# A change to a kernel

A Trainium2 kernel in Tile for eight cores. Each change is traced through the code before it is run; then its result is given, and at the end why.

## The inputs

From the reference program:

~~~python
kernel_name = 'mk_conv_seq_d2_conv_nchw192_8c7def'
~~~

The reference program's inputs, by name, type and shape, before any split over the cores:

~~~text
x: bfloat16 [16, 192, 56, 56]
L0_conv_norm1_g: bfloat16 [192]
L0_conv_norm1_b: bfloat16 [192]
L0_conv_qkv_w: bfloat16 [192, 576]
L0_conv_qkv_b: bfloat16 [576]
L0_conv_proj_w: bfloat16 [192, 192]
L0_conv_proj_b: bfloat16 [192]
L0_conv_rel_bias: bfloat16 [169, 6]
L0_conv_norm2_g: bfloat16 [192]
L0_conv_norm2_b: bfloat16 [192]
L0_conv_fc1_w: bfloat16 [192, 768]
L0_conv_fc1_b: bfloat16 [768]
L0_conv_fc2_w: bfloat16 [768, 192]
L0_conv_fc2_b: bfloat16 [192]
L1_conv_w1: bfloat16 [48, 192]
L1_conv_gamma: bfloat16 [48]
L1_conv_beta: bfloat16 [48]
L1_conv_running_mean: bfloat16 [48]
L1_conv_running_var: bfloat16 [48]
L1_conv_w2: bfloat16 [1728, 48]
L1_conv_b2: bfloat16 [1728]
L1_conv_bias: bfloat16 [192]
~~~

## The kernel

This version passes the check below.

~~~python
from contextlib import ExitStack
import ml_dtypes
import numpy as np
from concourse import bass, mybir
from concourse.libnrt import (
    PhysicalAddress,
    get_dma_mask_from_physical,
    logical_to_physical_core_id,
)
F32 = mybir.dt.float32
BF16 = mybir.dt.bfloat16
AF = mybir.ActivationFunctionType
ALU = mybir.AluOpType
AX = mybir.AxisListType
C = 192
NT = 392
HW = 3136
NEG = -1.0e30
NSS = 8
XB = 4
SBUF0 = 6
SCALE = 32 ** -0.5
PAY = 3 + 84
LO, HI, FULL = slice(0, 64), slice(64, 128), slice(0, 128)
HALF = (LO, HI)
def input_shard_spec():
    return {}
def dap(t, offset, dims):
    return bass.AP(tensor=t.tensor if isinstance(t, bass.AP) else t, offset=offset, ap=[list(d) for d in dims])
def masks():
    out = np.zeros((128, 2, 8, 49), np.float32)
    last = np.array([0, 0, 0, 0, 1, 1, 1])
    row = np.repeat(last, 7)
    col = np.tile(last, 7)
    for half in range(2):
        q = slice(64 * half, 64 * half + 49)
        out[q, 0, 7] = np.where(col[:, None] != col[None, :], NEG, 0.0)
        for w in range(8):
            out[q, 1, w] = np.where(row[:, None] != row[None, :], NEG, 0.0)
    return out[:, :, [0, 4, 1, 5, 2, 6, 3, 7]]
class Body:
    def __init__(self, tc, ins, outs):
        self.tc = tc
        self.nc = tc.nc
        self.ins = ins
        self.outs = outs
        self.st = {}
    def setup(self, ctx):
        tc, nc, ins = self.tc, self.nc, self.ins
        ent = ctx.enter_context
        self.wp = wp = ent(tc.sbuf_pool(name="wp", bufs=1))
        self.psG = ent(tc.psum_pool(name="psG", bufs=4))
        self.psS = ent(tc.psum_pool(name="psS", bufs=4))
        self.xp = ent(tc.sbuf_pool(name="xp", bufs=XB))
        self.r4 = ent(tc.sbuf_pool(name="r4", bufs=4))
        self.wk = ent(tc.sbuf_pool(name="wk", bufs=2))
        self.w1p = ent(tc.sbuf_pool(name="w1p", bufs=2))
        self.ownp = ent(tc.sbuf_pool(name="ownp", bufs=2))
        sctx = ExitStack()
        sp = sctx.enter_context(tc.sbuf_pool(name="setup", bufs=1))
        cst = np.zeros((128, 512), np.float32)
        cst[:, 0:128] = np.eye(128)
        cst[0:64, 128:192] = 1.0
        cst[64:128, 192:256] = 1.0
        cst[:49, 256:305] = np.eye(49)[::-1]
        cst[0, 320:322] = 1.0
        flg = np.zeros((8, 128), np.float32)
        flg[7] = 1.0
        cstd = nc.inline_tensor(cst.astype(ml_dtypes.bfloat16))
        flgd = nc.inline_tensor(flg)
        mskd = nc.inline_tensor(masks().reshape(128, -1))
        def row(tile_ap, key, eng):
            eng.dma_start(out=tile_ap, in_=dap(ins[key], 0, [[192, 1], [64, 3], [0, 2], [1, 64]]))
        vnames = ("L0_conv_norm1_b", "L0_conv_norm2_g", "L0_conv_norm2_b", "L0_conv_proj_b", "L0_conv_fc2_b", "L1_conv_bias")
        va = sp.tile([1, 3, 2, 64], BF16, name="va")
        vt = sp.tile([6, 3, 2, 64], BF16, name="vt")
        csb = wp.tile([128, 512], BF16, name="csb")
        wq = sp.tile([128, 3, 576], BF16, name="wq")
        wf1 = sp.tile([128, 3, 768], BF16, name="wf1")
        wsrc = lambda key, cols: dap(ins[key], 0, [[cols, 64], [64 * cols, 3], [1, cols]])
        row(va[:], "L0_conv_norm1_g", nc.sync)
        nc.scalar.dma_start(out=csb[:], in_=cstd[:, :])
        nc.sync.dma_start(out=wq[LO], in_=wsrc("L0_conv_qkv_w", 576))
        nc.scalar.dma_start(out=wq[HI], in_=wsrc("L0_conv_qkv_w", 576))
        for i, k in enumerate(vnames):
            row(vt[i : i + 1], k, nc.gpsimd)
        self.pid = nc.sync.partition_id()
        self.load(0)
        qbr = sp.tile([1, 576], BF16, name="qbr")
        nc.scalar.dma_start(out=qbr[:], in_=dap(ins["L0_conv_qkv_b"], 0, [[576, 1], [1, 576]]))
        tk = sp.tile([49, 7, 7, 6], BF16, name="tk")
        for r in range(7):
            nc.gpsimd.dma_start(
                out=tk[7 * r : 7 * r + 7].rearrange("p a b h -> p a (b h)"),
                in_=dap(ins["L0_conv_rel_bias"], 78 * r, [[6, 7], [78, 7], [1, 42]]),
            )
        self.load(1)
        self.flag = wp.tile([128, 1], F32, name="flag")
        nc.sync.dma_start(out=self.flag[:], in_=flgd[bass.ds(self.pid, 1), :].rearrange("o p -> p o"))
        msk = sp.tile([128, 2, 8, 49], F32, name="msk")
        nc.sync.dma_start(out=msk[:].rearrange("p v w k -> p (v w k)"), in_=mskd[:, :])
        self.wpj = wp.tile([96, 2, 192], BF16, name="wpj")
        nc.sync.dma_start(out=self.wpj[:], in_=dap(ins["L0_conv_proj_w"], 0, [[192, 96], [96 * 192, 2], [1, 192]]))
        self.load(2)
        for h in range(2):
            nc.sync.dma_start(out=wf1[HALF[h]], in_=wsrc("L0_conv_fc1_w", 768))
        f1r = sp.tile([1, 768], BF16, name="f1r")
        nc.sync.dma_start(out=f1r[:], in_=dap(ins["L0_conv_fc1_b"], 0, [[768, 1], [1, 768]]))
        self.wf2 = wp.tile([128, 6, 192], BF16, name="wf2")
        nc.sync.dma_start(out=self.wf2[:], in_=dap(ins["L0_conv_fc2_w"], 0, [[192, 128], [128 * 192, 6], [1, 192]]))
        w1b = sp.tile([48, 192], BF16, name="w1b")
        nc.sync.dma_start(out=w1b[:], in_=ins["L1_conv_w1"][:, :])
        w2b = sp.tile([128, 3, 4, 48], BF16, name="w2b")
        b2t = sp.tile([128, 3, 4], BF16, name="b2t")
        for h in range(2):
            nc.sync.dma_start(
                out=w2b[64 * h : 64 * h + 64].rearrange("p c t r -> p c (t r)"),
                in_=dap(ins["L1_conv_w2"], 0, [[432, 64], [432 * 64, 3], [1, 192]]),
            )
            nc.sync.dma_start(out=b2t[64 * h : 64 * h + 64], in_=dap(ins["L1_conv_b2"], 0, [[9, 64], [576, 3], [1, 4]]))
        bnr = sp.tile([4, 48], BF16, name="bnr")
        for i, k in enumerate(("gamma", "beta", "running_mean", "running_var")):
            nc.sync.dma_start(out=bnr[i : i + 1], in_=dap(ins["L1_conv_" + k], 0, [[48, 1], [1, 48]]))
        for t in range(3, min(XB, NSS)):
            self.load(t)
        self.csb = csb
        self.ident = csb[:, 0:128]
        self.ones = csb[:, 128:256]
        J = csb[0:49, 256:305]
        one1 = csb[0:1, 320:321]
        self.eps = wp.tile([128, 1], F32, name="eps")
        nc.vector.memset(self.eps[:], 1e-5)
        self.qt = [wp.tile([128, 8, 64], BF16, name=f"qt{i}") for i in range(6)]
        self.y1 = [wp.tile([128, 4, 3, 2, 64], BF16, name=f"y1_{i}") for i in range(2)]
        self.P = [wp.tile([128, 3, 4, 128], BF16, name=f"P_{i}") for i in range(2)]
        self.cv = [wp.tile([128, 3, 9, 57], BF16, name=f"cv{i}") for i in range(3)]
        self.pl2 = [wp.tile([128, 3, 2], F32, name=f"pl2_{i}") for i in range(2)]
        self.t4 = [wp.tile([49, 2, 2], BF16, name=f"t4_{i}") for i in range(2)]
        for t in self.y1:
            nc.gpsimd.memset(t[:].rearrange("p w c a k -> p (w c a) k")[:, :, 49:64], 0.0)
        for t in self.qt:
            nc.vector.memset(t[:, :, 49:64], 0.0)
        va_ps = self.psG.tile([128, 1024], BF16, name="psG")
        for ch in range(3):
            nc.tensor.transpose(va_ps[:, 2 * ch : 2 * ch + 1], va[:, ch].rearrange("p a b -> p (a b)"), one1)
        g1 = wp.tile([128, 3, 1], F32, name="g1")
        nc.vector.tensor_copy(g1[:], va_ps[:, 0:6].rearrange("p (c v) -> p c v", c=3)[:, :, 0:1])
        def fold(w, g, cols, name):
            gw = wp.tile([128, 3, cols], BF16, name="gw" + name)
            n = cols // 2
            for ch in range(3):
                nc.vector.tensor_scalar(gw[:, ch], w[:, ch], g(ch), None, ALU.mult)
            for h in range(2):
                m = self.bG()
                for ch in range(3):
                    nc.tensor.matmul(m[:, 0:n], self.ones, gw[:, ch, h * n : h * n + n], start=ch == 0, stop=ch == 2)
                for ch in range(3):
                    nc.vector.scalar_tensor_tensor(
                        gw[:, ch, h * n : h * n + n], m[:, 0:n], -1.0 / C, gw[:, ch, h * n : h * n + n], ALU.mult, ALU.add
                    )
            return gw
        with tc.high_priority():
            self.A0(0, nc.vector)
        self.wqk = fold(wq, lambda ch: g1[:, ch], 576, "q")
        def bmm(out, w, c0, n, vi, row):
            for ch in range(3):
                nc.tensor.matmul(out, w[0:64, ch, c0 : c0 + n], vecb[0:64, ch, vi : vi + 1], start=ch == 0, stop=False)
            nc.tensor.matmul(out, row[0:1, c0 : c0 + n], one1, start=False, stop=True)
        vps = self.psG.tile([128, 1024], BF16, name="psG")
        for ch in range(3):
            nc.tensor.transpose(vps[:, 8 * ch : 8 * ch + 6], vt[:, ch].rearrange("p a b -> p (a b)"), csb[0:6, 0:6])
        vv = vps[:, 0:24].rearrange("p (c v) -> p c v", c=3)[:, :, 0:6]
        vecb = wp.tile([128, 3, 6], BF16, name="vecb")
        vecf = wp.tile([128, 3, 6], F32, name="vecf")
        nc.vector.tensor_copy(vecb[:], vv)
        nc.vector.tensor_copy(vecf[:], vv)
        self.f2b = vecf[:, :, 4]
        self.cb = vecf[:, :, 5]
        self.qkb = wp.tile([128, 4], F32, name="qkb")
        vbp = wp.tile([96, 2], BF16, name="vbp")
        def biases():
            bps = self.bG()
            cols = lambda t, c, n, p: bmm(bps[p : p + n, t : t + 1], wq, c, n, 0, qbr)
            for t, c in ((0, 0), (1, 192)):
                cols(t, c, 128, 0)
            for t, c in ((2, 128), (3, 320)):
                for p in (0, 64):
                    cols(t, c, 64, p)
            for t, c in ((4, 384), (5, 480)):
                cols(t, c, 96, 0)
            qk = lambda v: v.rearrange("p (t c) -> p c t", c=2)
            nc.scalar.activation(qk(self.qkb[:])[:, 0], qk(bps[:, 0:4])[:, 0], AF.Copy, scale=SCALE)
            nc.scalar.copy(qk(self.qkb[:])[:, 1], qk(bps[:, 0:4])[:, 1])
            nc.scalar.copy(vbp[:], bps[0:96, 4:6])
        def tables():
            for t in self.P:
                nc.gpsimd.memset(t[:].rearrange("p h w (a k) -> p (h w a) k", a=2)[:, :, 49:64], 0.0)
            tps = self.bS()
            nc.vector.memset(tps[:, 0:147], 0.0)
            tkf = tk[:].rearrange("p a b h -> p (a b) h")
            for hp in range(3):
                for ab in range(2):
                    nc.tensor.matmul(
                        tps[64 * ab : 64 * ab + 49, hp * 49 : hp * 49 + 49], tkf[:, :, hp + 3 * ab], J, start=True, stop=True
                    )
            self.tab = wp.tile([128, 3, 8, 49], BF16, name="tab")
            mm = sp.tile([128, 1, 8, 49], F32, name="mm")
            nc.vector.scalar_tensor_tensor(
                mm[:].rearrange("p o w k -> p (o w k)"), msk[:, 1].rearrange("p w k -> p (w k)"), self.flag[:],
                msk[:, 0].rearrange("p w k -> p (w k)"), ALU.mult, ALU.add,
            )
            tv = tps[:, 0:147].rearrange("p (s o k) -> p s o k", o=1, k=49).broadcast_to([128, 3, 8, 49])
            nc.vector.tensor_tensor(self.tab[:], tv, mm[:].broadcast_to([128, 3, 8, 49]), ALU.add)
            pps = self.bG()
            self.pjb = wp.tile([128, 3], F32, name="pjb")
            for ch in range(3):
                for h in range(2):
                    for a in range(2):
                        nc.tensor.matmul(
                            pps[64 * h : 64 * h + 64, ch : ch + 1], self.wpj[:, a, ch * 64 : ch * 64 + 64],
                            vbp[:, a : a + 1], start=a == 0, stop=a == 1,
                        )
            nc.vector.tensor_tensor(self.pjb[:], pps[:, 0:3], vecf[:, :, 3], ALU.add)
        def rest():
            for t in self.cv:
                nc.gpsimd.memset(t[:, :, :, 0:1], 0.0)
            for t in self.pl2:
                nc.gpsimd.memset(t[:], 0.0)
            for t in self.t4:
                nc.gpsimd.memset(t[:, 0], 1.0)
                nc.gpsimd.memset(t[:, 1], 0.0)
            self.wf1p = fold(wf1, lambda ch: vecf[:, ch, 1:2], 768, "f")
            fps = self.bG()
            for m in range(6):
                bmm(fps[:, m : m + 1], wf1, 128 * m, 128, 2, f1r)
            self.f1bp = wp.tile([128, 6], F32, name="f1bp")
            nc.vector.tensor_copy(self.f1bp[:], fps[:, 0:6])
        def routing():
            w1d = sp.tile([48, 3, 2, 64], BF16, name="w1d")
            for h in range(2):
                nc.gpsimd.tensor_copy(w1d[:, :, h], w1b[:].rearrange("p (c f) -> p c f", c=3))
            w2c = sp.tile([128, 3, 4, 49], BF16, name="w2c")
            nc.gpsimd.tensor_copy(w2c[:, :, :, 0:48], w2b[:])
            nc.gpsimd.tensor_copy(w2c[:, :, :, 48], b2t[:])
            self.w1T = wp.tile([128, 3, 48], F32, name="w1T")
            t1 = self.psG.tile([128, 1024], BF16, name="psG")
            for ch in range(3):
                nc.tensor.transpose(
                    t1[:, ch * 48 : ch * 48 + 48], w1d[:, ch].rearrange("p a b -> p (a b)"), csb[0:48, 0:48]
                )
            nc.scalar.copy(self.w1T[:], t1[:, 0:144].rearrange("p (c r) -> p c r", c=3))
            self.w2T = wp.tile([49, 3, 4, 128], BF16, name="w2T")
            for ch in range(3):
                t2 = self.psG.tile([128, 1024], BF16, name="psG")
                for t in range(4):
                    nc.tensor.transpose(t2[0:49, t * 128 : t * 128 + 128], w2c[:, ch, t], self.ident)
                nc.scalar.copy(self.w2T[:, ch], t2[0:49, 0:512].rearrange("p (t c) -> p t c", t=4))
            bnt = self.psG.tile([128, 1024], BF16, name="psG")
            nc.tensor.transpose(bnt[0:48, 0:4], bnr[:], csb[0:4, 0:4])
            bn = wp.tile([48, 4], F32, name="bn")
            nc.scalar.copy(bn[:], bnt[0:48, 0:4])
            self.bnA = wp.tile([48, 1], F32, name="bnA")
            self.bnB = wp.tile([48, 1], F32, name="bnB")
            rs = wp.tile([48, 1], F32, name="bnrs")
            nc.scalar.activation(rs[:], bn[:, 3:4], AF.Ln, bias=self.eps[0:48])
            nc.scalar.activation(rs[:], rs[:], AF.Exp, scale=-0.5)
            nc.vector.tensor_tensor(rs[:], rs[:], bn[:, 0:1], ALU.mult)
            nc.vector.scalar_tensor_tensor(self.bnB[:], bn[:, 2:3], -1.0, rs[:], ALU.mult, ALU.mult)
            nc.vector.tensor_tensor(self.bnB[:], self.bnB[:], bn[:, 1:2], ALU.add)
            nc.vector.tensor_scalar(self.bnA[:], rs[:], 1.0 / HW, None, ALU.mult)
            self.pidp = nc.gpsimd.partition_id()
            self.pidv = nc.vector.partition_id()
            sctx.close()
        return biases, tables, rest, routing
    def bG(self):
        return self.psG.tile([128, 512], F32, name="psG")
    def warm(self, n):
        b = self.bG()
        for _ in range(n):
            self.nc.tensor.matmul(b[:], self.ident, self.csb[:], start=True, stop=True)
    def bS(self):
        return self.psS.tile([128, 512], F32, name="psS")
    def load(self, t):
        nc = self.nc
        x = self.xp.tile([128, 3, 7, 56], BF16, name="x")
        xd = self.ins["x"]
        r0 = self.pid * 7 + 3
        r1 = ((self.pid + 1) % 8) * 7
        for h in range(2):
            for d0, n, r in ((0, 4, r0), (4, 3, r1)):
                src = xd[2 * t + h, :, bass.ds(r, n), :].rearrange("(c p) r w -> p c (r w)", p=64)
                nc.sync.dma_start(out=x[64 * h : 64 * h + 64, :, d0 : d0 + n].rearrange("p c r w -> p c (r w)"), in_=src)
        self.st[t] = {"x": x}
    def sums(self, xw, eng, xeng=None, act=False):
        sq = self.wk.tile([128, 8, 3, 49], BF16, name="sq")
        xs = self.wk.tile([128, 8, 49], BF16, name="xs")
        ss = self.wk.tile([128, 8, 49], BF16, name="ss")
        xeng = xeng or eng
        xeng.tensor_tensor(xs[:], xw[:, :, 0], xw[:, :, 1], ALU.add)
        xeng.tensor_tensor(xs[:], xs[:], xw[:, :, 2], ALU.add)
        if act:
            self.nc.scalar.activation(sq[:], xw[:], AF.Square)
        else:
            eng.tensor_tensor(sq[:], xw[:], xw[:], ALU.mult)
        eng.tensor_tensor(ss[:], sq[:, :, 0], sq[:, :, 1], ALU.add)
        eng.tensor_tensor(ss[:], ss[:], sq[:, :, 2], ALU.add)
        return xs, ss
    def var(self, xs, ss):
        nc = self.nc
        m2 = self.wk.tile([128, NT], F32, name="m2")
        pm, pq = self.bG(), self.bG()
        nc.tensor.matmul(pm[:, 0:NT], self.ones, xs[:].rearrange("p w k -> p (w k)"), start=True, stop=True)
        nc.scalar.activation(m2[:], pm[:, 0:NT], AF.Square, scale=1.0 / C)
        nc.tensor.matmul(pq[:, 0:NT], self.ones, ss[:].rearrange("p w k -> p (w k)"), start=True, stop=True)
        nc.vector.scalar_tensor_tensor(m2[:], pq[:, 0:NT], 1.0 / C, m2[:], ALU.mult, ALU.subtract)
        nc.vector.tensor_scalar(m2[:], m2[:], 0.0, 1e-5, ALU.max, ALU.add)
        return m2
    def rstd(self, m2):
        nc = self.nc
        nc.scalar.activation(m2[:], m2[:], AF.Ln)
        r = self.wk.tile([128, 8, 1, 49], BF16, name="rstd")
        nc.scalar.activation(r[:].rearrange("p w o k -> p (w o k)"), m2[:], AF.Exp, scale=-0.5)
        return r
    def norm(self, xw, m2, y):
        r = self.rstd(m2)
        self.nc.vector.tensor_tensor(y, xw[:], r[:].broadcast_to([128, 8, 3, 49]), ALU.mult)
    def A0(self, t, eng):
        nc = self.nc
        d = self.st[t]
        x = d.pop("x")
        xw = self.r4.tile([128, 8, 3, 49], BF16, name="xw")
        xr = x[:].rearrange("p c r w -> p (c r) w")
        wr = xw[:].rearrange("p w c (r k) -> p w (c r) k", r=7)
        eng.tensor_copy(wr[:, 0:7], xr[:, :, 3:52].rearrange("p a (w k) -> p w a k", w=7))
        eng.tensor_copy(wr[:, 7, :, 0:4], xr[:, :, 52:56])
        eng.tensor_copy(wr[:, 7, :, 4:7], xr[:, :, 0:3])
        d["xw"] = xw
        d["s1"] = self.sums(xw, eng)
    def A0m(self, t):
        self.st[t]["m1"] = self.var(*self.st[t].pop("s1"))
    def A1r(self, t):
        self.st[t]["r1"] = self.rstd(self.st[t].pop("m1"))
    def A1y(self, t):
        d = self.st[t]
        y, r = self.y1[t % 2], d.pop("r1")
        for AB in range(2):
            w = slice(4 * AB, 4 * AB + 4)
            self.nc.vector.tensor_tensor(y[:, :, :, AB, 0:49], d["xw"][:, w], r[:, w].broadcast_to([128, 4, 3, 49]), ALU.mult)
    def A1(self, t, vev=None):
        nc = self.nc
        d = self.st[t]
        y = self.y1[t % 2]
        yv = y[:].rearrange("p w c a k -> p a w c k")
        q = [self.qt[3 * (t % 2) + i] for i in range(3)]
        k = [self.wk.tile([128, NT], BF16, name=f"k{i}") for i in range(3)]
        for T in range(2):
            b = [self.bG(), self.bG()]
            for ch in range(3):
                for s in range(2):
                    nc.tensor.matmul(
                        b[s][:, 0:NT], self.wqk[HALF[s], ch, 192 * T : 192 * T + 128], yv[HALF[s], :, :, ch, 0:49],
                        start=ch == 0, stop=ch == 2,
                    )
            if T == 0:
                for s in range(2):
                    nc.scalar.activation(
                        q[s][:, :, 0:49], b[s][:, 0:NT].rearrange("p (w k) -> p w k", w=8), AF.Identity, bias=self.qkb[:, 0:1],
                        scale=SCALE,
                    )
            yield
        for s in range(2):
            nc.scalar.activation(k[s][:], b[s][:, 0:NT], AF.Identity, bias=self.qkb[:, 1:2])
        b = [self.bG(), self.bG()]
        for ch in range(3):
            for s in range(2):
                for T in range(2):
                    o = 64 * (s ^ T)
                    nc.tensor.matmul(
                        b[T][o : o + 64, 0:NT], self.wqk[HALF[s], ch, 192 * T + 128 : 192 * T + 192], yv[HALF[s], :, :, ch, 0:49],
                        start=ch == 0, stop=ch == 2,
                    )
        yield
        nc.scalar.activation(
            q[2][:, :, 0:49], b[0][:, 0:NT].rearrange("p (w k) -> p w k", w=8), AF.Identity, bias=self.qkb[:, 2:3], scale=SCALE
        )
        for s in range(2):
            nc.scalar.activation(k[2][HALF[s]], b[1][HALF[1 - s], 0:NT], AF.Identity, bias=self.qkb[HALF[s], 3:4])
        V = [self.wk.tile([128, 4, 192], BF16, name=f"v{s}") for s in range(2)]
        d.update(q=q, k=k, V=V)
        for g in range(2):
            b = [self.bG(), self.bG()]
            for p2 in range(2):
                for ch in range(3):
                    for s in range(2):
                        rows = y[HALF[s], 2 * g + p2, ch].rearrange("p a k -> p (a k)")
                        nc.tensor.matmul(
                            b[s][:, 192 * p2 : 192 * p2 + 192], rows, self.wqk[HALF[s], ch, 384:576], start=ch == 0, stop=ch == 2
                        )
            for s in range(2):
                (vev or nc.scalar.copy)(
                    V[s][:, 2 * g : 2 * g + 2], b[s][:, 0:384].rearrange("p (w d) -> p w d", w=2)
                )
            yield
    def A2(self, t, s, norm_eng=None, ev=None):
        nc = self.nc
        d = self.st[t]
        vt = d["V"][s]
        P = self.P[s]
        banks = [self.bS() for _ in range(3)]
        for hp in range(3):
            nc.tensor.matmul(
                banks[hp][:, 0:NT], self.ident, self.tab[:, hp].rearrange("p w k -> p (w k)"), start=True, stop=True
            )
        for hp in range(3):
            for p in range(4):
                for AB in range(2):
                    w = p + 4 * AB
                    c = (2 * p + AB) * 49
                    for ab in range(2):
                        h = hp + 3 * ab
                        i, r = (s, 32 * h) if h < 4 else (2, 64 * s + 32 * (h - 4))
                        nc.tensor.matmul(
                            banks[hp][64 * ab : 64 * ab + 64, c : c + 49], d["q"][i][r : r + 32, w, :],
                            d["k"][i][r : r + 32, 49 * w : 49 * w + 49], start=False, stop=True, skip_group_check=True,
                        )
        yield
        for hp in range(3):
            sb = banks[hp]
            mx = self.wk.tile([128, 8, 1], BF16, name=f"mx{hp}")
            sv = sb[:, 0:NT].rearrange("p (w k) -> p w k", w=8)
            nc.vector.tensor_reduce(mx[:, :, 0], sv, AX.X, ALU.max, negate=True)
            nc.tensor.matmul(
                sb[:, 0:NT], self.ident, mx[:].broadcast_to([128, 8, 49]), start=False, stop=True, skip_group_check=True
            )
            nc.scalar.activation(P[:, hp].rearrange("p w (a k) -> p (w a) k", a=2)[:, :, 0:49], sv, AF.Exp)
        yield
        Pv = P[:].rearrange("p h w (a k) -> p (h w a) k", a=2)[:, :, 0:49]
        den = self.wk.tile([128, 24], F32, name="den")
        rec = self.wk.tile([128, 24, 1], F32, name="rec")
        nc.vector.tensor_reduce(den[:], Pv, AX.X, ALU.add)
        nc.vector.reciprocal(rec[:, :, 0], den[:])
        (norm_eng or nc.gpsimd).tensor_tensor(Pv, Pv, rec[:].broadcast_to([128, 24, 49]), ALU.mult)
        yield
        PT = self.wk.tile([128, 12, 2, 64], BF16, name="PT")
        for g in range(2):
            b = self.psS.tile([128, 1024], BF16, name="psS")
            for i in range(6):
                u = 6 * g + i
                nc.tensor.transpose(b[:, 128 * i : 128 * i + 128], P[:, u // 4, u % 4, :], self.ident)
            src = b[:, 0:768].rearrange("p (u a q) -> p u a q", u=6, a=2)
            (ev or nc.vector.tensor_copy)(PT[:, 6 * g : 6 * g + 6, :, 0:49], src[:, :, :, 0:49])
        yield
        oT = self.wk.tile([96, 2, 8, 49], BF16, name=f"oT{s}")
        o = [self.bS(), self.bS()]
        for hp in range(3):
            for p in range(4):
                for ab in range(2):
                    for AB in range(2):
                        rr = slice(64 * AB, 64 * AB + 49)
                        c = ab * 196 + p * 49
                        nc.tensor.matmul(
                            o[AB][32 * hp : 32 * hp + 32, c : c + 49], vt[rr, p, 96 * ab + 32 * hp : 96 * ab + 32 * hp + 32],
                            PT[rr, hp * 4 + p, ab, 0:49], start=True, stop=True,
                        )
        for AB in range(2):
            (ev or nc.vector.tensor_copy)(
                oT[:, :, 4 * AB : 4 * AB + 4].rearrange("p a w q -> p a (w q)"), o[AB][0:96, 0:NT].rearrange("p (a x) -> p a x", a=2)
            )
        d[f"oT{s}"] = oT
    def A3(self, t, xeng=None):
        nc = self.nc
        d = self.st[t]
        xw = d.pop("xw")
        x1 = self.r4.tile([128, 8, 3, 49], BF16, name="x1")
        for ch in range(3):
            b = self.bS() if ch < 2 else self.bG()
            for a in range(2):
                for s in range(2):
                    nc.tensor.matmul(
                        b[64 * s : 64 * s + 64, 0:NT], self.wpj[:, a, ch * 64 : ch * 64 + 64], d[f"oT{s}"][:, a].rearrange("p w q -> p (w q)"),
                        start=a == 0, stop=a == 1,
                    )
            nc.vector.scalar_tensor_tensor(
                x1[:, :, ch], b[:, 0:NT].rearrange("p (w k) -> p w k", w=8), self.pjb[:, ch : ch + 1], xw[:, :, ch],
                ALU.add, ALU.add,
            )
            yield
        d["x1"] = x1
        s = self.sums(x1, nc.vector, xeng, xeng is not None)
        yield
        d["m2"] = self.var(*s)
    def B(self, t):
        nc = self.nc
        d = self.st[t]
        x1 = d["x1"]
        yv = self.wk.tile([128, 8, 3, 49], BF16, name="y2")
        self.norm(x1, d.pop("m2"), yv[:])
        yield
        h = [self.w1p.tile([128, 6, NT], BF16, name=f"h{s}") for s in range(2)]
        d["h"] = h
        for m in range(6):
            b = [self.bG(), self.bG()]
            for ch in range(3):
                for s in range(2):
                    nc.tensor.matmul(
                        b[s][:, 0:NT], self.wf1p[HALF[s], ch, 128 * m : 128 * m + 128], yv[HALF[s], :, ch],
                        start=ch == 0, stop=ch == 2,
                    )
            for s in range(2):
                nc.scalar.activation(h[s][:, m], b[s][:, 0:NT], AF.Gelu, bias=self.f1bp[:, m : m + 1])
            yield
    def B2(self, t):
        nc = self.nc
        d = self.st[t]
        h, x1 = d.pop("h"), d.pop("x1")
        x2 = self.wk.tile([128, 8, 3, 49], BF16, name="x2")
        mine = self.wk.tile([128, PAY], F32, name="mine")
        sums = mine[:, 0:3]
        for ch in range(3):
            b = self.bS()
            for m in range(6):
                for s in range(2):
                    nc.tensor.matmul(
                        b[64 * s : 64 * s + 64, 0:NT], self.wf2[:, m, ch * 64 : ch * 64 + 64], h[s][:, m],
                        start=m == 0, stop=m == 5,
                    )
            nc.vector.scalar_tensor_tensor(
                x2[:, :, ch], b[:, 0:NT].rearrange("p (w k) -> p w k", w=8), self.f2b[:, ch : ch + 1], x1[:, :, ch],
                ALU.add, ALU.add, accum_out=sums[:, ch : ch + 1],
            )
            yield
        self.payload(t, x2, mine)
    def BF(self, t):
        nc = self.nc
        d = self.st[t]
        x1 = d.pop("x1")
        yv = self.wk.tile([128, 8, 3, 49], BF16, name="y2")
        self.norm(x1, d.pop("m2"), yv[:])
        yield
        h = [self.w1p.tile([128, 6, NT], BF16, name=f"h{s}") for s in range(2)]
        x2 = self.wk.tile([128, 8, 3, 49], BF16, name="x2")
        mine = self.wk.tile([128, PAY], F32, name="mine")
        acc = None
        def fc2(*ms):
            for ch, m in ((ch, m) for ch in range(3) for m in ms):
                for s in range(2):
                    nc.tensor.matmul(
                        acc[ch][64 * s : 64 * s + 64, 0:NT], self.wf2[:, m, ch * 64 : ch * 64 + 64], h[s][:, m],
                        start=m == 0, stop=m == 5,
                    )
        for m in range(6):
            b = [self.bG(), self.bG()]
            for ch in range(3):
                for s in range(2):
                    nc.tensor.matmul(
                        b[s][:, 0:NT], self.wf1p[HALF[s], ch, 128 * m : 128 * m + 128], yv[HALF[s], :, ch],
                        start=ch == 0, stop=ch == 2,
                    )
            for s in range(2):
                nc.scalar.activation(h[s][:, m], b[s][:, 0:NT], AF.Gelu, bias=self.f1bp[:, m : m + 1])
            if acc is None:
                acc = [self.bS() for _ in range(3)]
            if m > 1:
                fc2(m - 2)
            yield
        fc2(4, 5)
        for ch in range(3):
            nc.vector.scalar_tensor_tensor(
                x2[:, :, ch], acc[ch][:, 0:NT].rearrange("p (w k) -> p w k", w=8), self.f2b[:, ch : ch + 1], x1[:, :, ch],
                ALU.add, ALU.add, accum_out=mine[:, ch : ch + 1],
            )
        self.payload(t, x2, mine)
    def payload(self, t, x2, mine):
        nc = self.nc
        d = self.st[t]
        cv = self.cv[t % 3]
        x2r = x2[:].rearrange("p w c (r k) -> p c r w k", r=7)
        pay = mine[:, 3:PAY].bitcast(BF16).rearrange("p (c w) -> p c w", c=3)
        nc.vector.tensor_copy(pay[:, :, 3:52].rearrange("p c (w k) -> p c w k", w=7), x2r[:, :, 6, 0:7])
        nc.vector.tensor_copy(pay[:, :, 52:56], x2r[:, :, 6, 7, 0:4])
        nc.vector.tensor_copy(pay[:, :, 0:3], x2r[:, :, 6, 7, 4:7])
        cc = self.cc
        cc.remote_dma_broadcast_einops(self.every[t][:], mine[:], remote_sem=cc.sems[t], repeat="R p f -> S p R f")
        cc.wait_inc(cc.sems[t], 16, acquire=[self.every[t][:]])
        for ch in range(3):
            nc.gpsimd.tensor_copy(cv[:, ch, 1:8, 4:53].rearrange("p r (w k) -> p r w k", w=7), x2r[:, ch, :, 0:7])
        nc.gpsimd.tensor_copy(cv[:, :, 1:8, 53:57], x2r[:, :, :, 7, 0:4])
        nc.gpsimd.tensor_copy(cv[:, :, 1:8, 1:4], x2r[:, :, :, 7, 4:7])
        d["cv"] = cv
    def Cw(self, t, by, last=False, pool_sum=False):
        nc = self.nc
        d = self.st[t]
        ev = self.every[t]
        cv = d["cv"]
        gn = self.wk.tile([128, 3, 58], BF16, name="gn")
        nflat = cv[:].rearrange("p c r w -> p c (r w)")
        eng, pid = (nc.vector, self.pidv) if last else (nc.gpsimd, self.pidp)
        eng.tensor_scalar(gn[:], nflat[:, :, 4 * 57 : 4 * 57 + 58], self.flag[:], -1.0, ALU.mult, ALU.mult)
        prev = (pid + 7) % 8
        eng.tensor_copy(cv[:, :, 0, 1:57], ev[:].bitcast(BF16)[:, bass.ds(prev, 1), 6 : 2 * PAY].rearrange("p o (c w) -> p (o c) w", c=3))
        pl2 = self.pl2[t % 2]
        if pool_sum:
            s4 = self.wk.tile([128, 4, 3], F32, name="s4")
            nc.gpsimd.tensor_tensor(s4[:], ev[:, 0:4, 0:3], ev[:, 4:8, 0:3], ALU.add)
            nc.gpsimd.tensor_tensor(s4[:, 0:2], s4[:, 0:2], s4[:, 2:4], ALU.add)
            for h in range(2):
                nc.gpsimd.tensor_tensor(pl2[HALF[h], :, h], s4[HALF[h], 0], s4[HALF[h], 1], ALU.add)
        else:
            sums = ev[:, :, 0:3].rearrange("p r f -> p f r")
            for h in range(2):
                nc.vector.tensor_reduce(pl2[HALF[h], :, h], sums[HALF[h]], AX.X, ALU.add)
        yield
        tp = self.bG()
        for ch in range(3):
            nc.tensor.matmul(tp[0:48, 0:2], self.w1T[:, ch], pl2[:, ch], start=ch == 0, stop=ch == 2)
        tt = self.wk.tile([48, 2], F32, name="tt")
        t4 = self.t4[t % 2]
        nc.vector.tensor_scalar(tt[:], tp[0:48, 0:2], self.bnA[:], self.bnB[:], ALU.mult, ALU.add)
        nc.vector.tensor_scalar(t4[0:48, 0], tt[:], 0.0, None, ALU.max)
        nc.vector.scalar_tensor_tensor(t4[0:48, 1], tt[:], 0.0, t4[0:48, 0], ALU.max, ALU.subtract)
        yield
        wps = self.bG()
        for u in range(12):
            nc.tensor.matmul(
                wps[:, 4 * u : 4 * u + 4], self.w2T[:, u // 4, u % 4], t4[:].rearrange("p k h -> p (k h)"), start=True, stop=True
            )
        wt = self.wk.tile([128, 12], F32, name="wt")
        w3 = wps[:, 0:48].rearrange("p (u k h) -> p u h k", k=2, h=2)
        for h in range(2):
            nc.vector.tensor_reduce(wt[HALF[h]], w3[HALF[h], :, h], AX.X, ALU.add)
        yield
        dg = self.wk.tile([128, 12, 128], BF16, name="dg")
        for k in range(6) if last else (0, 1, 2, 3, 8, 9, 10, 11) if by == "dve" else () if by == "act" else range(4):
            nc.vector.tensor_scalar(dg[:, k], self.ident, wt[:, k : k + 1], None, ALU.mult)
        for k in (6, 7, 8, 9, 10, 11) if last else (8, 9, 10, 11, 0, 1, 2, 3) if by == "act" else ():
            nc.scalar.activation(dg[:, k], self.ident, AF.Copy, scale=wt[:, k : k + 1])
        for k in () if last else (4, 8) if by == "pool" else (4,):
            nc.gpsimd.tensor_tensor(
                dg[:, k : k + 4], self.ident.rearrange("p (o c) -> p o c", o=1).broadcast_to([128, 4, 128]),
                wt[:, k : k + 4].rearrange("p (u o) -> p u o", o=1).broadcast_to([128, 4, 128]), ALU.mult,
            )
        d["dg"], d["gn"] = dg, gn
    def Cc(self, t, act=(), order=(0, 1, 2)):
        nc = self.nc
        d = self.st.pop(t)
        cv, dg, gn = d["cv"], d["dg"], d["gn"]
        if t < SBUF0:
            self.own[t] = self.ownp.tile([128, 3, NT], BF16, name="own")[:]
        else:
            self.own[t] = self.recv[t][0][:, :, 168:560]
        out = self.own[t]
        for ch in order:
            b = self.bG()
            flat = cv[:, ch].rearrange("p r c -> p (r c)")
            for k in range(4):
                dr, dc = (-1, k - 1) if k < 3 else (0, -1)
                st = (1 + dr) * 57 + 1 + dc
                rhs = flat[:, st : st + 399].rearrange("p (r c) -> p r c", c=57)[:, :, 0:56]
                nc.tensor.matmul(b[:, 0:NT], dg[:, 4 * ch + k], rhs, start=k == 0, stop=False)
            for k in range(3):
                nc.tensor.matmul(b[:, 224:280], dg[:, 4 * ch + k], gn[:, ch, k : k + 56], start=False, stop=k == 2)
            if ch in act:
                nc.scalar.activation(out[:, ch], b[:, 0:NT], AF.Identity, bias=self.cb[:, ch : ch + 1])
            else:
                nc.vector.tensor_scalar(out[:, ch], b[:, 0:NT], self.cb[:, ch : ch + 1], None, ALU.add)
            yield
    def send(self, *items):
        nc, tc, cc = self.nc, self.tc, self.cc
        pieces = []
        for t, sems in items:
            buf, at = self.recv[t]
            own = self.own[t]
            for c, sem in sems.items() if isinstance(sems, dict) else enumerate(sems):
                if t < SBUF0:
                    cs = slice(c * NT, c * NT + NT) if len(sems) > 1 else slice(0, 3 * NT)
                    src = own.rearrange("p c k -> p (c k)")[:, cs]
                    to = lambda r, at=at, cs=cs: [(at(r - 1)[:, cs], slice(None))]
                    acq = buf[:, :, cs]
                else:
                    c, sl = c if isinstance(c, tuple) else (c, FULL)
                    src, acq = own[sl, c], buf[sl, c]
                    to = lambda r, b=buf[sl, c]: (
                        [(b[:, 168 + NT * r : 168 + NT * r + NT], slice(None))]
                        if r < 7
                        else [(b[:, 168 + NT * 7 :], slice(0, 224)), (b[:, 0:168], slice(224, NT))]
                    )
                pieces.append((src, to, acq, cc.sems[sem]))
        for arm in tc.SwitchCoreId([mybir.EngineType.Pool], n=256):
            rank = arm.logical % 8
            if rank == 0:
                masks = []
                for r in range(1, 8):
                    src = logical_to_physical_core_id(arm.logical + r, arm.node_id_4)
                    masks.append(bin(get_dma_mask_from_physical(src, arm.pa.phys)).count("1"))
                for _, to, acq, sem in pieces:
                    cc.wait_inc(sem, sum(m * len(to(r + 1)) for r, m in enumerate(masks)), acquire=[acq])
            else:
                dst = logical_to_physical_core_id(arm.logical - rank, arm.node_id_4)
                pa = PhysicalAddress.from_phys(dst, node_id=arm.node_id_4)
                for src, to, _, sem in pieces:
                    for d, cs in to(rank):
                        cc.remote_dma(
                            d, src[:, cs], remote_sem=sem,
                            pid=pa.pnc, routing_id=pa.rid, dma_engine_mask=get_dma_mask_from_physical(arm.pa.phys, dst),
                        )
        for t, sems in items:
            buf, at = self.recv[t]
            puts = []
            for h in range(2):
                base = (2 * t + h) * C * HW
                sl = HALF[h]
                if t >= SBUF0:
                    for c in range(3):
                        puts.append((c, buf[sl, c], base + c * 64 * HW, [[HW, 64], [1, HW]]))
                    continue
                for c in range(3):
                    mid = buf[0:6, sl, c * NT : c * NT + NT].rearrange("r p f -> p r f")
                    puts.append((c, mid, base + c * 64 * HW + 560, [[HW, 64], [NT, 6], [1, NT]]))
                last = at(6)[sl].rearrange("p (c k) -> p c k", c=3)
                for src, row in ((last[:, :, 0:224], 52), (last[:, :, 224:], 0), (self.own[t][sl], 3)):
                    puts.append((3, src, base + row * 56, [[HW, 64], [64 * HW, 3], [1, src.shape[2]]]))
            if len(sems) > 1:
                first = [c[0] if isinstance(c, tuple) else c for c in sems] if isinstance(sems, dict) else [0, 1, 2, 3]
                puts.sort(key=lambda v: first.index(v[0]))
            for _, *a in puts:
                self.put(*a)
    def put(self, src, offset, dims):
        self.nc.sync.dma_start(out=dap(self.outs[0], offset, dims), in_=src, cond=self.pid == 0)
def run(*gens):
    live = [g for g in gens if g is not None]
    while live:
        for g in list(live):
            try:
                next(g)
            except StopIteration:
                live.remove(g)
def step(g):
    if g is not None:
        next(g, None)
def kernel(tc, ins, outs):
    nc = tc.nc
    with ExitStack() as ctx:
        bd = Body(tc, ins, outs)
        biases, tables, rest, routing = bd.setup(ctx)
        bd.own = [None] * NSS
        ctx.enter_context(tc.manual_schedule(engines={mybir.EngineType.Activation, mybir.EngineType.PE}))
        nc.scalar.preload_act_table_set("natural_log_exp_and_others")
        def go(*gens):
            for g in gens:
                step(g)
        def hi(*gens):
            with tc.high_priority():
                go(*gens)
        biases()
        bd.A0m(0)
        bd.warm(8)
        bd.A1r(0)
        with tc.high_priority():
            bd.A1y(0)
        bd.A0(1, nc.vector)
        a1 = bd.A1(0, nc.vector.tensor_copy)
        go(a1)
        tables()
        go(a1)
        bd.A0m(1)
        go(a1, a1)
        bd.A1r(1)
        go(a1, a1)
        with tc.high_priority():
            bd.A1y(1)
        bd.A0(2, nc.gpsimd)
        for t in range(XB, XB + 3):
            bd.load(t)
        a1, a3 = bd.A1(1), bd.A3(0)
        s0, s1 = (bd.A2(0, k, (nc.gpsimd, nc.vector)[k], nc.scalar.copy) for k in range(2))
        go(s0, a1, a1, s0, a1, s1)
        hi(s0)
        go(a1, s1, a1, a1)
        bd.A0m(2)
        hi(s1)
        bd.A1r(2)
        bd.A1y(2)
        hi(s0)
        rest()
        hi(s1, s0, s1)
        go(a3, a3, a3)
        bd.A0(3, nc.gpsimd)
        if 3 + XB < NSS:
            bd.load(3 + XB)
        live = lambda f, t, *a: f(t, *a) if 0 <= t < NSS else None
        w = None
        for i in range(2, NSS):
            a1 = live(bd.A1, i)
            s0 = live(bd.A2, i - 1, 0)
            s1 = live(bd.A2, i - 1, 1, nc.vector if i == 2 else None)
            a3p, a3 = a3, live(bd.A3, i - 1, nc.gpsimd if i == NSS - 1 else None)
            b = live(bd.B, i - 2)
            b2 = live(bd.B2, i - 3)
            wp, w = w, live(bd.Cw, i - 3, "dve" if i == NSS - 1 else "pool")
            c = live(bd.Cc, i - 4, (0, 1, 2))
            if i >= 1:
                nc.scalar.preload_act_table_set("natural_log_exp_and_others")
            if i == 2:
                order = (a3p, a1, a1, s0, a3p, a1, s0, s1, s0, a1, s1, b, a1)
            else:
                order = (a1, a1, s0, wp, a1, s0, wp, a3p, wp, s0, s1, a1, a1, a3p, s1)
            for g in order:
                step(g)
            if i + 1 < NSS:
                with tc.high_priority():
                    bd.A0m(i + 1)
            step(s1)
            if i == 3:
                hi(b)
            elif i > 3:
                step(b)
            step(c)
            if i == 2:
                routing()
            if i + 1 < NSS:
                bd.A1r(i + 1)
            for g in (s0 if i == 2 else None, c, c, c, b2, b2, a1):
                step(g)
            if i + 1 < NSS:
                bd.A1y(i + 1)
            if i == 3:
                hi(b, b)
            else:
                go(b, b)
            for g in (b2, b2, s0, s1, b, b):
                step(g)
            with tc.high_priority():
                step(w)
            for g in (s0, s1):
                step(g)
            if i + 2 < NSS:
                bd.A0(i + 2, nc.gpsimd)
                if i + 2 + XB < NSS:
                    bd.load(i + 2 + XB)
            for g in (b, b):
                step(g)
            if i >= 4:
                bd.send((i - 4, [8 + i - 4]))
            for g in (a3, a3, a3):
                step(g)
            if i == 2:
                late = ctx.enter_context(tc.sbuf_pool(name="late", bufs=1))
                bd.every = [late.tile([128, 8, PAY], F32, name=f"every{t}") for t in range(NSS)]
                bd.recv = []
                for t in range(NSS):
                    if t < SBUF0:
                        rb = nc.dram_tensor(f"recv{t}", [7, 128, 3 * NT], BF16)
                        bd.recv.append((rb[:, :, :], lambda r, b=rb: b[r]))
                    else:
                        rb = late.tile([128, 3, HW], BF16, name=f"recv{t}")
                        bd.recv.append((rb[:], None))
                bd.cc = ctx.enter_context(
                    tc.collective(
                        replica_groups=[list(range(8))], shared_outs=[*(e[:] for e in bd.every), *(q[0] for q in bd.recv)],
                        sems=8 + 4 + 13,
                    )
                )
            for g in (a1, s0, s1, a3p, b, b2, c, wp):
                if g is not None:
                    assert next(g, "end") == "end"
        T = NSS - 1
        preload = lambda: nc.scalar.preload_act_table_set("natural_log_exp_and_others")
        s0, s1 = bd.A2(T, 0, None, nc.scalar.copy), bd.A2(T, 1)
        a3p, a3 = a3, bd.A3(T)
        b, b2, b26, f = bd.B(T - 1), bd.B2(T - 2), bd.B2(T - 1), bd.BF(T)
        w4, w5, w6 = w, bd.Cw(T - 2, "pool", pool_sum=True), bd.Cw(T - 1, "act")
        c4, c5, c6 = bd.Cc(T - 3, (2,)), bd.Cc(T - 2), bd.Cc(T - 1, (0, 1, 2), (1, 2, 0))
        preload()
        go(s0, a3p, b2)
        hi(s0, w4)
        go(s1)
        hi(s0)
        go(b2)
        hi(w4, s1, s1)
        go(b2, a3p)
        hi(s0)
        go(b, b2, w4)
        hi(s0)
        go(c4, c4, b)
        hi(w5, s1)
        go(b)
        hi(s1)
        hi(w5, a3, a3, a3)
        go(c4, c4)
        bd.send((4, [12, 13, 14]))
        go(b)
        hi(w5)
        go(b)
        hi(a3)
        go(w5, b, c5, b)
        hi(a3)
        preload()
        hi(f)
        go(c5, c5, c5)
        bd.send((5, [15, 16, 17]))
        go(b26, b26, b26, b26)
        go(f, f, f, w6, f, f, w6, f, w6, w6)
        hi(f)
        run(c6)
        for _ in bd.Cw(T, "act", True):
            bd.warm(3)
        run(bd.Cc(T))
        bd.send((6, {1: 18, 2: 19, 0: 20}), (7, {0: 21, 1: 22, (2, LO): 23, (2, HI): 24}))
~~~

## The check

Each version is built for the chip and then run in the instruction-level simulator with its race detector on. The run must end, and the outputs must be finite and agree with the reference within bounds. A version can fail by a data race, a semaphore race, a deadlock, NaN or inf, wrong values, a read of memory that it has not written, or a refusal by the build. The simulator fills memory that was never written with NaN and refuses most reads of bytes that still belong to an earlier tile. Tile gives a tile its slot at its first write; tiles of one tag take their slots in the order in which the code first writes them, while other ready work may be reordered; a deadlock over slots is found when the kernel is built.

## Change 1, to the kernel above

~~~diff
--- before.py
+++ after.py
@@ -719,8 +719,9 @@
                 last = at(6)[sl].rearrange("p (c k) -> p c k", c=3)
                 for src, row in ((last[:, :, 0:224], 52), (last[:, :, 224:], 0), (self.own[t][sl], 3)):
                     puts.append((3, src, base + row * 56, [[HW, 64], [64 * HW, 3], [1, src.shape[2]]]))
-            if len(sems) > 1:
+            if isinstance(sems, dict) or len(sems) > 1:
                 first = [c[0] if isinstance(c, tuple) else c for c in sems] if isinstance(sems, dict) else [0, 1, 2, 3]
+                puts = [v for v in puts if v[0] in first]
                 puts.sort(key=lambda v: first.index(v[0]))
             for _, *a in puts:
                 self.put(*a)
@@ -869,7 +870,7 @@
         a3p, a3 = a3, bd.A3(T)
         b, b2, b26, f = bd.B(T - 1), bd.B2(T - 2), bd.B2(T - 1), bd.BF(T)
         w4, w5, w6 = w, bd.Cw(T - 2, "pool", pool_sum=True), bd.Cw(T - 1, "act")
-        c4, c5, c6 = bd.Cc(T - 3, (2,)), bd.Cc(T - 2), bd.Cc(T - 1, (0, 1, 2), (1, 2, 0))
+        c4, c5, c6 = bd.Cc(T - 3, (2,)), bd.Cc(T - 2), bd.Cc(T - 1, (0, 2), (1, 2, 0))
         preload()
         go(s0, a3p, b2)
         hi(s0, w4)
@@ -899,10 +900,11 @@
         go(c5, c5, c5)
         bd.send((5, [15, 16, 17]))
         go(b26, b26, b26, b26)
-        go(f, f, f, w6, f, f, w6, f, w6, w6)
+        go(f, f, f, w6, f, w6, f, w6, f, w6, c6)
+        bd.send((6, {1: 18}))
         hi(f)
         run(c6)
         for _ in bd.Cw(T, "act", True):
             bd.warm(3)
         run(bd.Cc(T))
-        bd.send((6, {1: 18, 2: 19, 0: 20}), (7, {0: 21, 1: 22, (2, LO): 23, (2, HI): 24}))
+        bd.send((6, {2: 19, 0: 20}), (7, {0: 21, 1: 22, (2, LO): 23, (2, HI): 24}))
~~~

### Trace

1. The diff, in order.
 - `send`: the guard becomes `isinstance(sems, dict) or len(sems) > 1`, and `puts` is filtered to channels named in `first`.
 - `c6`: `act` goes from `(0, 1, 2)` to `(0, 2)`, so channel 1 leaves its psG bank through the Vector engine.
 - The `go` line: `w6` steps move among the `f` steps and one `c6` step is added.
 - A new `send((6, {1: 18}))` precedes `hi(f)`; the last send keeps `{2: 19, 0: 20}` for tile 6.

2. Filter. For list callers of length 3, `(4, [12,13,14])` and `(5, [15,16,17])`, `first = [0, 1, 2, 3]`, and `puts` holds keys 0 to 3, so all 6 + 6 entries survive. Length-1 lists skip the branch. For `{1: 18}`, `first = [1]`: of 6 puts, 2 remain (h = 0, 1). For `{2: 19, 0: 20}`, `first = [2, 0]`: 4 remain. For tile 7, `first = [0, 1, 2, 2]`: all 6 remain. Tile 6 gets 2 + 4 = 6 stores, each output region once.

3. Generator counts. `f` had one step from `hi(f)`; the old line gave six more (m = 0..5), and the new line has f,f,f then f,f,f: six. `Cw` has three yields and a tail; the new line has four `w6`, so `d["dg"], d["gn"]` are set before `c6` runs `d["cv"], d["dg"], d["gn"]`. `self.st.pop(6)` now comes earlier; what follows reads `st[7]` only. `run(c6)` then takes channels 2 and 0.

4. Who writes what the early channel reads? With order `(1, 2, 0)`, channel 1 uses dg[4..7]. For `by == "act"` the Pool line with `(4,)` writes dg[4:8]; scalar writes 8..11 and 0..3. `cv` is `self.cv[0]`, filled by payload(6) and by `Cw` row 0. `payload(7)` writes `self.cv[1]`, whose last reader c4 is finished. No clash of buffers.

5. PSUM slots. The psG first writes run f4 pair, tp, f5 pair, wps, f6 pair, c6's bank. With 4 slots, c6's bank needs any one slot free; f5's second tile, for one, is released by a Gelu earlier on the manually ordered scalar queue. At the new c6 step the three `acc` banks sit in psS, a different pool, so nothing loops. wps is written before f6, and its reader `tensor_reduce` needs no later PE work.

6. Accumulation in c6's bank: k = 0 has `start=True` over 0:392, and the gn matmuls add on 224:280. No second group enters that bank; the `acc` groups, still open, own other banks. The Trainium skill's PSUM page limits a clearing matmul to its own 2 KiB bank, so they keep their sums.

7. The new eviction: `tensor_scalar` reads fp32 PSUM with one fp32 pointer scalar and writes bf16 to SBUF. A single PSUM tensor input is legal on VectorE, and the same branch serves c5.

8. Does the early send touch bytes still being written? `own[6]` is `recv[6][:, :, 168:560]`. The piece reads `own[FULL, 1]` and acquires `buf[FULL, 1]`, elements 3136..6271 of each partition row. Channels 2 and 0, written later, lie at 6272 up and at 0..3135. Remote cores write channel 1 at 168 + 392r for r = 1..6, then 2912: and 0:168; none meets 168:560. The stores read only `buf[sl, 1]`, after the acquire.

9. Semaphore 18: core 0 has one wait for the mask counts, doubled for r = 7, where `to` gives two copies; 224 + 168 = 392 columns. Senders issue matching copies once. Semaphores 19 and 20 keep one wait each, so no second user appears.

10. Can core 0's Pool wait on 18 close a cycle across cores? Other cores need every[6] for channel 1. Core 0 broadcasts that in payload(6), traced in the b26 steps and required by its own c6 channel 1, which its send depends on through `recv[6]`. The others' send needs nothing of tile 7. If `hi(f)` lifts broadcast 7 or its wait ahead of the send, those need only the peers' payload(7), which also does not need core 0 past 18. Both orders end.

11. Earlier `w6` steps make PE wait sooner for every[6]; all cores broadcast that before this line, so it costs only time. Tags gn, s4, wt and dg see the same first-write order: Cw(5), Cw(6), Cw(7). dg of Cw(7) needs c5's dg released, which is done.

12. Weighing: no fault is found. The riskiest new access is the channel 1 send and store while channels 2 and 0 of the same tile are unwritten; `src, acq = own[sl, c], buf[sl, c]` and the put filter confine it to channel 1. What remains is how region tracking treats the split tile, and coarser tracking would only add order. The forecast is a pass.

Verdict before the run: it passes the check (chance of passing: 86 in 100).

### Result

The version passed the check.

## Why change 1 passed

A near version read memory that it had not written, or went out of bounds:

~~~text
concourse.bass_interp.WorkerFailure: Worker process crashed during simulation: 1 (exit code 1)
Worker 1 raised RuntimeError: Attempt to read data for sbuf tensor recv6_1488 (id: 156) accessed memory that's uninitialized
~~~

From that version to this one:

~~~diff
--- before.py
+++ after.py
@@ -720,5 +720,5 @@
                 for src, row in ((last[:, :, 0:224], 52), (last[:, :, 224:], 0), (self.own[t][sl], 3)):
                     puts.append((3, src, base + row * 56, [[HW, 64], [64 * HW, 3], [1, src.shape[2]]]))
-            if len(sems) > 1:
+            if isinstance(sems, dict) or len(sems) > 1:
                 first = [c[0] if isinstance(c, tuple) else c for c in sems] if isinstance(sems, dict) else [0, 1, 2, 3]
                 puts = [v for v in puts if v[0] in first]
~~~

The riskiest point is the early `bd.send((6, {1: 18}))`, because channels 2 and 0 of `recv[6]` are unwritten when it is issued: `run(c6)` comes later, and `bd.send((6, {2: 19, 0: 20}), ...)` brings the peers' pieces. The guard `isinstance(sems, dict) or len(sems) > 1` keeps it right. It admits the one-entry dict, so `puts = [v for v in puts if v[0] in first]` with `first = [1]` leaves 2 of the 6 stores. Those two read `buf[sl, 1]`, behind the acquire of `buf[FULL, 1]`. The later call stores the other 4.

The near version differs only in the guard `len(sems) > 1`. With `len({1: 18})` equal to 1, the filter is skipped. All 6 stores are then issued, and four read channels 0 and 2 before any writer. The message, "recv6_1488 ... accessed memory that's uninitialized", names the buffer. It does not name the store, but the guard is the only line that differs and those four stores are all that it adds, so the refused read is one of theirs. Its worker 1 is not tied by the printed text to a core. In the original kernel, the single send of tile 6 listed all three channels after `run(c6)`, so every store followed its writers.

The deciding rule is the checker's refusal of never-written bytes, applied to code order. Here a wait declared for one channel covers, of the stores, only those that read the buffers in `acquire=`.

On a chip. No chip run of this version is shown, and a pass in the simulator leaves that open.

The trace in hindsight. Steps 2 and 8 decided it: 2 stores, then 4, confined to channel 1. Step 2 did not say that the old guard would miss a one-entry dict.

Step 10 is false in "core 0's Pool wait on 18": `cc.wait_inc` only declares the gain and holds no engine itself; core 0's later uses of `buf[FULL, 1]` wait for it. It is also false in "which its send depends on": in the arm for rank 0, core 0 sends nothing.

Step 11 is false in listing `s4` under "Cw(5), Cw(6), Cw(7)": only Cw(5) has `pool_sum=True`, so `s4` is made once.

The pass settles for the checker step 12's doubt about region tracking of the split tile.

To carry over. When a send is split by channel, check for each call, a one-entry call included, that the guard around the store filter really runs, and that every remaining store reads only bytes that this core has already written or that the peers' pieces of that call bring, behind its acquire.
